# A change to a kernel

A Trainium2 kernel in raw Bass. Each change is traced through the code before it is run; then its result is given, and at the end why.

## The inputs

From the reference program:

~~~python
kernel_name = 'mk_prb_d1_jaxref_r8_5bf8eb'
_drawn_inputs = setup_inputs
def setup_inputs(seed: int=0):
    np.random.seed(seed)
    _w = jnp.asarray
    def _L0_attn_setup():
        import jax, jax.numpy as jnp
        import numpy as np
        import math
        HIDDEN = 256
        NUM_HEADS = 16
        HEAD_SIZE = HIDDEN // NUM_HEADS
        BATCH = 2
        SEQ = 256
        key = jax.random.key(seed)
        k_x, k_wq, k_bq, k_wo, k_bo = jax.random.split(key, 5)
        scale_in = 1.0 / math.sqrt(HIDDEN)
        return {'x': jax.random.normal(k_x, (BATCH, SEQ, HIDDEN), dtype=jnp.float32), 'Wqkv': jax.random.normal(k_wq, (HIDDEN, 3 * HIDDEN), dtype=jnp.float32) * scale_in, 'bqkv': jax.random.normal(k_bq, (3 * HIDDEN,), dtype=jnp.float32) * 0.01, 'Wo': jax.random.normal(k_wo, (HIDDEN, HIDDEN), dtype=jnp.float32) * scale_in, 'bo': jax.random.normal(k_bo, (HIDDEN,), dtype=jnp.float32) * 0.01}
    _L0_attn_in = _L0_attn_setup()
    def _L0_ffn_setup():
        import jax, jax.numpy as jnp
        import numpy as np
        _FP8_DTYPE = jnp.float8_e4m3fn
        _FP8_MAX = 448.0
        key = jax.random.key(seed)
        k_x, k_w = jax.random.split(key)
        B, S, IN, OUT = (2, 1024, 256, 256)
        x = jax.random.normal(k_x, (B, S, IN), dtype=jnp.float32)
        w_f32 = jax.random.normal(k_w, (OUT, IN), dtype=jnp.float32) * 0.02
        weight = w_f32.astype(_FP8_DTYPE)
        weight_scale = jnp.asarray(1.5, dtype=jnp.float32)
        input_scale = jnp.asarray(0.75, dtype=jnp.bfloat16)
        return {'x': x, 'weight': weight, 'weight_scale': weight_scale, 'input_scale': input_scale}
    _L0_ffn_in = _L0_ffn_setup()
    _d = {'L0_attn_x': _L0_attn_in['x'], 'L0_attn_Wqkv': _L0_attn_in['Wqkv'], 'L0_attn_bqkv': _L0_attn_in['bqkv'], 'L0_attn_Wo': _L0_attn_in['Wo'], 'L0_attn_bo': _L0_attn_in['bo'], 'L0_ffn_weight': _L0_ffn_in['weight'], 'L0_ffn_weight_scale': _L0_ffn_in['weight_scale'], 'L0_ffn_input_scale': _L0_ffn_in['input_scale']}
    _x0 = _d['L0_attn_x']
    _d['L0_attn_x'] = jax.random.normal(jax.random.fold_in(jax.random.key(seed), 1), (8, 256, 256), dtype=_x0.dtype)
    del _x0
    return _d
def setup_inputs(seed=0):
    import zlib
    import numpy as np
    out = dict(_drawn_inputs(seed))
    spreads = {}
    factors = {'L0_attn_bqkv': 5.51, 'L0_attn_bo': 6.672}
    for name, (base, spread) in spreads.items():
        noise = np.random.default_rng([zlib.crc32(name.encode()), seed]).standard_normal(out[name].shape)
        drawn = base * np.exp(spread * noise) if base else spread * noise
        out[name] = jnp.asarray(drawn.astype(out[name].dtype))
    for name, factor in factors.items():
        out[name] = (out[name] * factor).astype(out[name].dtype)
    return out
~~~

## The kernel

This version passes the check below. Parts that the changes do not touch are left out, as marked.

~~~python
from contextlib import ExitStack
import concourse.bass as bass
from concourse import mybir
ALU = mybir.AluOpType
ACT = mybir.ActivationFunctionType
AX_X = mybir.AxisListType.X
BF16 = mybir.dt.bfloat16
FP16 = mybir.dt.float16
F32 = mybir.dt.float32
I32 = mybir.dt.int32
U8 = mybir.dt.uint8
U16 = mybir.dt.uint16
P = 128
B = 8
S = 256
D = 256
H = 16
HD = D // H
TB = S // P
KT = D // P
HALF = H // 2
SLOTS = 6
EPS = 1e-5
SCALE = HD ** -0.5
MASKED = -10000.0 / SCALE
FP8_MAX = 448.0
PARTS = 3
Q_ROWS = (0, 0, 1, 0, 1, 2)
K_ROWS = (0, 1, 0, 2, 1, 0)
BLOCKS = len(Q_ROWS)
PROD = HD * BLOCKS
STACKS = 3
FIXED_ROWS = 32
ROW_MAX = PROD
ROW_MASK = PROD + PARTS
MB = 5
MASK_ROWS = -(-P // MB)
K_SOFT = PROD + PARTS
K_MAX = ROW_MASK + MASK_ROWS
G = 2.0 ** 24
MASK_C = 16.0
NVC = HD + 1
USES = {
# ... lines 44 to 46 left out
EARLY = B - 2
USES_BEFORE = {"A": [("k", 0), ("k", 1)], "B": [("xT", 0), ("q", 0), ("xT", 1), ("q", 1), ("v", 0)]}
FIRST, LAST = -1, B + 1
class Step:
    def __init__(self, n):
        self.n, self.like, self.par = n, n, n % 2
    def has(self, off):
        return 0 <= self.like + off < B
    def uses(self, bank):
        uses = [(who, off) for who, off in USES[bank]
                if self.has(off) and (who, self.like + off) not in USES_BEFORE[bank]]
        if bank == "A" and self.like == EARLY + 1:
            uses.remove(("max_h1", 0))
        return uses
    def does(self, name):
        return name in [who for bank in "AB" for who, _ in self.uses(bank)]
    def use_before(self, bank, name):
        uses = self.uses(bank)
        at = [who for who, _ in uses].index(name)
        if at:
            return uses[at - 1][0], self.n + uses[at - 1][1]
        for back in range(1, self.like - FIRST + 1):
            uses = Step(self.n - back).uses(bank)
            if uses:
                return uses[-1][0], self.n - back + uses[-1][1]
        return USES_BEFORE[bank][-1]
def all_steps(eng, run):
    for n in range(FIRST, LAST + 1):
        run(Step(n))
def wait(eng, sem, value):
    if value > 0:
        eng.wait_ge(sem, value)
def build(nc, x, wqkv, bqkv, wo, bo, w8, w8_scale, in_scale, out):
    ctx = ExitStack()
    with ctx:
        def sb(name, shape, dt=F32):
            return ctx.enter_context(nc.sbuf_tensor(name, shape, dt))
        def psum(name, shape, dt=F32):
            return ctx.enter_context(nc.psum_tensor(name, shape, dt))
        def sem(name):
            return ctx.enter_context(nc.semaphore(name))
        ident = sb("ident", [P, P])
# ... lines 89 to 91 left out
        fixed_q = sb("fixed_q", [FIXED_ROWS, TB, P], BF16)
        fixed_k = sb("fixed_k", [FIXED_ROWS, TB, P], BF16)
# ... lines 94 to 110 left out
        w8T = sb("w8T", [P, KT, D], BF16)
# ... lines 112 to 114 left out
        inv_in_scale = sb("inv_in_scale", [P, 1])
        ffn_scale = sb("ffn_scale", [P, 1])
        NT = B * TB
        x_all = sb("x_all", [P, NT, D])
        stats = sb("stats", [P, NT, 6])
        mean_var = sb("mean_var", [P, NT, 2])
        var_eps = sb("var_eps", [P, NT])
        std = sb("std", [P, NT])
        rstd0 = sb("rstd0", [P, NT])
        rstd_sq = sb("rstd_sq", [P, NT])
        rstd_e = sb("rstd_e", [P, NT])
        rstd_f = sb("rstd_f", [P, NT])
        rstd = sb("rstd", [P, NT])
# ... lines 128 to 137 left out
        q_stack = sb("q_stack", [P, STACKS, H, S], BF16)
        k_stack = sb("k_stack", [P, STACKS, H, S], BF16)
# ... lines 140 to 157 left out
        ps1 = psum("ps1", [P, 1024])
        ps2 = psum("ps2", [P, 1024])
        pso = psum("pso", [P, 2, 2, S])
        bank = {"A": psum("bankA", [P, 512]), "B": psum("bankB", [P, 512])}
        x_landed = [sem(f"x{g}_landed") for g in range(3)]
        w_landed, bqk_landed, ffn_landed = sem("w_landed"), sem("bqk_landed"), sem("ffn_landed")
        wv_landed, proj_landed = sem("wv_landed"), sem("proj_landed")
        floor_ready = sem("floor_ready")
        const_ready, pool_chain = sem("const_ready"), sem("pool_chain")
        w_ordered = sem("w_ordered")
        init_dve = sem("init_dve")
        bqk_ready, bqk_mm, bqk_col_ready = sem("bqk_ready"), sem("bqk_mm"), sem("bqk_col_ready")
        v_ones_ready = sem("v_ones_ready")
        bias_mm, bv_T_ready, out_bias_ready = sem("bias_mm"), sem("bv_T_ready"), sem("out_bias_ready")
        std_ready = sem("std_ready")
        dve_chain, w8_mm, w8T_ready = sem("dve_chain"), sem("w8_mm"), sem("w8T_ready")
# ... lines 174 to 177 left out
        part2_ready, split_ready = sem("part2_ready"), sem("split_ready")
# ... lines 179 to 195 left out
                "suffix": (masked_ready, 2, 2),
                "o0": (norm_step, 6, 1), "o1": (norm_step, 6, 4),
                "norm_o0": (oT_ready, 2, 1), "norm_o1": (oT_ready, 2, 2),
                "ffn": (y1_ready, 1, 1), "proj": (y_ready, 1, 1)}
        FIXED_DMAS = 2
        BLOCK_DMAS = 2 * BLOCKS
        WARM_UP = 18
        NEG = 4
        CONSTS = 3
        X_GROUPS = ((0, TB), (TB, 2 * TB), (2 * TB, B * TB))
        def stack_full(b):
            turns = b // STACKS
            return 16 * (FIXED_DMAS + BLOCK_DMAS * (turns + 1) + turns)
        def split(eng, b, par, qk):
            j = "qk".index(qk)
            pt, r = parts[qk], rest[qk]
            wait(eng, rest_ready, 2 * b + j + 1)
            eng.tensor_scalar(pt[:, par, 1], r[:], 1.0, 1.0, ALU.mult, ALU.mult).then_inc(part2_ready, 1)
            wait(eng, part2_ready, 2 * b + j + 1)
            for k in range(KT):
                ins = eng.tensor_tensor(pt[:, par, 2, k], r[:, k], pt[:, par, 1, k], ALU.subtract)
            ins.then_inc(split_ready, 1)
        def upper(words):
            return words.bitcast(BF16)[..., 1::2]
        def neg_cols(half, t):
            return upper(neg[:, half, t].rearrange("p r h -> p (r h)"))
# ... lines 222 to 224 left out
        def _(sp):
            def load_x(g):
                lo, hi = X_GROUPS[g]
                sp.dma_start(x_all[:, lo:hi, :], x_tok[:, lo:hi, :]).then_inc(x_landed[g], 16)
            def fixed_in_stack(i):
                for dst, rows in ((k_stack, fixed_k), (q_stack, fixed_q)):
                    sp.dma_start(dst[ROW_MAX:ROW_MAX + FIXED_ROWS, i],
                                 rows[:].rearrange("r t p -> r (t p)").unsqueeze(1).to_broadcast([FIXED_ROWS, H, S])
                                 ).then_inc(stack_landed[i], 16)
# ... lines 234 to 243 left out
            for t, src in ((in_scale_bf[:], in_scale.partition_broadcast(P)),
                           (w8_scale_f[:], w8_scale.partition_broadcast(P)),
                           (w8_raw[:], w8.bitcast(U8).rearrange("(k p) n -> p k n", p=P))):
                sp.dma_start(t, src).then_inc(ffn_landed, 16)
            sp.dma_start(wqkv_sb[:, :, 2 * D:], w_in[:, :, 2 * D:]).then_inc(wv_landed, 16)
            sp.dma_start(bv_all[:], bqkv[2 * D:3 * D].partition_broadcast(P)).then_inc(wv_landed, 16)
            load_x(2)
            sp.dma_start(bo_all[:], bo.partition_broadcast(P)).then_inc(proj_landed, 16)
            sp.dma_start(wo_sb[:], wo.rearrange("(k p) n -> p k n", p=P)).then_inc(proj_landed, 16)
            sp.wait_ge(const_ready, 2)
            def blocks(b, qk, part):
                stack = (q_stack, k_stack)["qk".index(qk)]
                for i, held in enumerate((Q_ROWS, K_ROWS)["qk".index(qk)]):
                    if held == part:
                        sp.dma_start(stack[i:PROD:BLOCKS, b % STACKS].rearrange("d (h o) t -> d h (o t)", o=2),
                                     parts[qk][:, b % 2, part].rearrange("p o t -> p (o t)")
                                     ).then_inc(stack_landed[b % STACKS], 16)
            def to_stack(b):
                if b >= STACKS:
                    sp.wait_ge(ph2_mm, SLOTS * (b - STACKS + 1))
                    sp.dma_start(q_stack[ROW_MAX:ROW_MASK, b % STACKS],
                                 fixed_q[0:PARTS].rearrange("r t p -> r (t p)").unsqueeze(1).to_broadcast([PARTS, H, S])
                                 ).then_inc(stack_landed[b % STACKS], 16)
                for j, qk in enumerate("qk"):
                    sp.wait_ge(part1_ready, 2 * b + j + 1)
                    blocks(b, qk, 0)
                for j, qk in enumerate("qk"):
                    sp.wait_ge(part2_ready, 2 * b + j + 1)
                    blocks(b, qk, 1)
                    sp.wait_ge(split_ready, 2 * b + j + 1)
                    blocks(b, qk, 2)
            def max_to_stack(b, par, half):
                wait(sp, max_rows_ready, 2 * b + half + 1)
                sp.dma_start(q_stack[ROW_MAX:ROW_MASK, b % STACKS, HALF * half:HALF * half + HALF, :],
                             max_rows[:, half, :]).then_inc(max_landed[half], 16)
# ... lines 279 to 288 left out
                if st.does("xT"):
                    to_stack(n + 2)
                if st.has(1):
                    max_to_stack(n + 1, 1 - p, 0)
            fixed_in_stack(0)
            to_stack(0)
            fixed_in_stack(1)
            to_stack(1)
            fixed_in_stack(2)
            all_steps(sp, run)
            for par in range(2):
                sp.wait_ge(out_landed[par], 16 + 16 * B // 2)
        @block.gpsimd
        def _(pool):
            steps = [0]
            def link(ins):
                steps[0] += 1
                ins.then_inc(pool_chain, 1)
                pool.wait_ge(pool_chain, steps[0])
# ... lines 308 to 312 left out
            link(pool.affine_select(out=ident[:], in_=ident[:], compare_op=ALU.not_equal, fill=1.0,
                                    base=0, pattern=[[-1, P]], channel_multiplier=1))
            pool.tensor_copy(ident_bf[:], ident[:]).then_inc(const_ready, 1)
            link(pool.memset(fixed_k[0:PARTS], 1.0))
            link(pool.affine_select(out=fixed_q[:], in_=fixed_q[:], compare_op=ALU.is_ge, fill=G,
                                    base=MB * PARTS, pattern=[[0, TB], [1, P]], channel_multiplier=-MB))
            for j in range(MB):
# ... lines 320 to 324 left out
                if j < MB - 1:
                    link(ins)
            ins.then_inc(const_ready, 1)
            pool.affine_select(out=later[:], in_=later[:], compare_op=ALU.is_gt, fill=0.0,
                               base=0, pattern=[[-1, P]], channel_multiplier=1).then_inc(const_ready, 1)
            link(pool.memset(neg_floor[:], -MASKED))
            pool.affine_select(out=neg_floor[:, TB - 1], in_=neg_floor[:, TB - 1], compare_op=ALU.not_equal,
# ... lines 332 to 350 left out
            def round_x(b, par):
                wait(pool, quant_dve, 4 * b + 4)
                for k in range(KT):
                    ins = pool.tensor_tensor(x_sum[:, k], x_clip[:, par, k], x_big[:, par, k], ALU.add)
                ins.then_inc(quant_pool, 1)
                wait(pool, quant_pool, 2 * b + 1)
                wait(pool, ffn_mm, b - 1)
                for k in range(KT):
                    ins = pool.tensor_tensor(xq[:, par, k], x_sum[:, k], x_big[:, par, k], ALU.subtract)
                ins.then_inc(quant_pool, 1)
            def residual(b):
                wait(pool, y1_ready, b)
                for t in range(TB):
                    ins = pool.tensor_tensor(xb[:, t], x_all[:, TB * b + t, :], out_bias[:], ALU.add)
                ins.then_inc(xb_ready, 1)
            def run(st):
# ... lines 367 to 383 left out
                    causal(n, 5)
                if st.like == 0:
                    residual(1)
            pool.wait_ge(split_ready, 2)
            for qk in "qk":
                split(pool, 1, 1, qk)
            round_x(0, 0)
            pool.wait_ge(out_bias_ready, 1)
            for g in range(3):
                pool.wait_ge(x_landed[g], 16)
            residual(0)
            all_steps(pool, run)
        @block.scalar
        def _(act):
            def square_roots(g):
                lo, hi = X_GROUPS[g]
                act.wait_ge(init_dve, 2 * g + 1)
                act.activation(std[:, lo:hi], var_eps[:, lo:hi], ACT.Sqrt).then_inc(std_ready, 1)
            def exponentials(st, b, i):
                c = SLOTS * b + i
                act.wait_ge(ph2_mm, c + 1)
                wait(act, pv_mm, c - SLOTS + 1)
                ps = ps1 if st.like == B - 1 and i % 2 else ps2
                act.activation(probs[:, i, :], ps[:], ACT.Exp, scale=SCALE).then_inc(exp_done, 1)
            def part1(b, par, qk, bk):
                j = "qk".index(qk)
                act.wait_ge((q_mm, k_mm)[j], b + 1)
                if b >= 2:
                    act.wait_ge(stack_landed[(b - 2) % STACKS], stack_full(b - 2))
                for half in range(2):
                    ins = act.activation(parts[qk][:, par, 0, half, :], bank[bk][:, half * S:half * S + S],
                                         ACT.Identity, bias=bqk_col[:, 2 * half + j:2 * half + j + 1])
                ins.then_inc(part1_ready, 1)
            def values_out(b, par):
                act.wait_ge(v_mm, b + 1)
                wait(act, pv_mm, SLOTS * (b - 1))
                wait(act, suffix_mm, b - 1)
                act.activation(v_sb[:, par, :, :, 0:HD], bank["B"][:].rearrange("p (t h d) -> p t h d", t=TB, h=H),
                               ACT.Copy).then_inc(v_ready, 1)
            def o_out(b, half):
                c = 2 * b + half
                act.wait_ge(pv_mm, SLOTS * b + 3 * half + 3)
                wait(act, o_mm, c - 1)
                act.activation(o_raw[:, half], pso[:, half], ACT.Copy).then_inc(o_raw_ready, 1)
            def oT_out(st, b, half, bk):
                c = 2 * b + half
                act.wait_ge(oT_mm, c + 1)
                wait(act, proj_mm, b - 1)
                src = (ps1[:, 512:512 + S], ps2[:, 0:S])[half] if st.like == B else bank[bk][:, 0:S]
                act.activation(oT[:, 1 - st.par, half], src, ACT.Copy).then_inc(oT_ready, 1)
            def max_out(b, par, half, bk):
                c = 2 * b + half
                act.wait_ge(neg_step, NEG * c + NEG)
                wait(act, masked_ready, 2 * (b - 1))
                act.activation(e_sb[:, par, :, HALF * half:HALF * half + HALF], e_arg[:, half], ACT.Exp,
                               scale=SCALE).then_inc(e_ready, 1)
                act.wait_ge(max_mm, c + 1)
                wait(act, max_landed[half], 16 * b)
                src = bank[bk].ap() if bk else ps1[:]
                act.activation(max_rows[:, half, :], src.bitcast(BF16)[0:PARTS * HALF, 0:S],
                               ACT.Copy).then_inc(max_rows_ready, 1)
            def xT_out(b, par):
                act.wait_ge(xT_mm, b + 1)
                wait(act, v_mm, b - 1)
                wait(act, quant_dve, 4 * (b - 2) + 1)
                act.activation(xT[:, par], bank["B"][:].rearrange("p (k s) -> p k s", k=KT), ACT.Copy).then_inc(xT_ready, 1)
            def no_next_batch(st):
                n = st.n
                exponentials(st, n, 0)
                exponentials(st, n, 1)
                o_out(n - 1, 1)
                oT_out(st, n - 1, 0, "A")
                for i in range(2, SLOTS):
                    exponentials(st, n, i)
                o_out(n, 0)
                oT_out(st, n - 1, 1, "A")
            def run(st):
# ... lines 461 to 481 left out
                if st.has(0):
                    exponentials(st, n, 3)
                if st.does("v"):
                    values_out(n + 1, 1 - p)
                if st.has(0):
                    o_out(n, 0)
                if st.has(1):
                    max_out(n + 1, 1 - p, 0, "B")
                if st.has(0):
                    exponentials(st, n, 4)
                if st.has(-1):
                    oT_out(st, n - 1, 1, "A")
                if st.has(0) and st.has(1):
# ... lines 495 to 508 left out
                    square_roots(1)
                    act.wait_ge(bqk_col_ready, 1)
                part1(b, b, "q", "B")
                part1(b, b, "k", "A")
            act.wait_ge(v_ones_ready, 1)
            values_out(0, 0)
            square_roots(2)
            all_steps(act, run)
        @block.vector
        def _(dve):
            steps = [0]
            def link(ins, s=dve_chain):
                steps[0] += 1
                ins.then_inc(s, 1)
                dve.wait_ge(s, steps[0])
            def moments(lo, hi):
                for t in range(lo, hi):
                    ins = dve.bn_stats(stats[:, t, :], x_all[:, t, :])
                return ins
            def variances(g):
                lo, hi = X_GROUPS[g]
                for t in range(lo, hi):
                    ins = dve.bn_aggr(mean_var[:, t, :], stats[:, t, :])
                link(ins)
                dve.tensor_scalar(var_eps[:, lo:hi], mean_var[:, lo:hi, 1], EPS, None, ALU.add).then_inc(init_dve, 1)
            def inverse_std(g):
                lo, hi = X_GROUPS[g]
                dve.wait_ge(std_ready, g + 1)
                link(dve.reciprocal(rstd0[:, lo:hi], std[:, lo:hi]))
                link(dve.tensor_tensor(rstd_sq[:, lo:hi], rstd0[:, lo:hi], rstd0[:, lo:hi], ALU.mult))
                link(dve.tensor_tensor(rstd_e[:, lo:hi], rstd_sq[:, lo:hi], var_eps[:, lo:hi], ALU.mult))
                link(dve.tensor_scalar(rstd_f[:, lo:hi], rstd_e[:, lo:hi], -0.5, 1.5, ALU.mult, ALU.add))
                dve.tensor_tensor(rstd[:, lo:hi], rstd0[:, lo:hi], rstd_f[:, lo:hi], ALU.mult).then_inc(init_dve, 1)
                dve.wait_ge(init_dve, 2 * g + 2)
            def normalise(b, par):
                wait(dve, xT_mm, b - 1)
                for t in range(TB):
                    i = TB * b + t
                    ins = dve.tensor_scalar(xn[:, par, t, :], x_all[:, i, :],
                                            mean_var[:, i, 0:1], rstd[:, i:i + 1],
                                            ALU.subtract, ALU.mult)
                ins.then_inc(xn_ready, 1)
            def scales():
                dve.wait_ge(ffn_landed, 3 * 16)
                link(dve.tensor_copy(in_scale_f[:], in_scale_bf[:]))
                dve.tensor_tensor(ffn_scale[:], in_scale_f[:], w8_scale_f[:], ALU.mult)
                link(dve.reciprocal(inv_in_scale[:], in_scale_f[:]))
            def fp8_weight_fields():
                link(dve.tensor_copy(w8_wide[:], w8_raw[:]))
                dve.tensor_scalar(w8_mag[:], w8_wide[:], 0x7F, 7, ALU.bitwise_and, ALU.logical_shift_left)
                link(dve.tensor_scalar(w8_sign[:], w8_wide[:], 0x80, 8, ALU.bitwise_and, ALU.logical_shift_left))
            def fp8_weight():
                link(dve.tensor_tensor(w8_bits[:], w8_mag[:], w8_sign[:], ALU.bitwise_or))
                dve.tensor_scalar(w8_bf[:], w8_bits[:].bitcast(FP16), 256.0, None, ALU.mult).then_inc(w8_ready, 1)
            def clip_x(b, par):
                dve.wait_ge(xT_ready, b + 1)
                dve.tensor_scalar(x_over[:], xT[:, par], inv_in_scale[:, 0:1], FP8_MAX,
                                  ALU.mult, ALU.min).then_inc(quant_dve, 1)
                dve.wait_ge(quant_dve, 4 * b + 1)
                wait(dve, quant_pool, 2 * (b - 1))
                dve.tensor_scalar(x_clip[:, par], x_over[:], -FP8_MAX, None, ALU.max).then_inc(quant_dve, 1)
            def magnitude_x(b, par):
                dve.wait_ge(quant_dve, 4 * b + 2)
                dve.tensor_scalar(x_exp[:].bitcast(I32), x_clip[:, par].bitcast(I32), 0x7F800000, None,
                                  ALU.bitwise_and).then_inc(quant_dve, 1)
                dve.wait_ge(quant_dve, 4 * b + 3)
                dve.tensor_scalar(x_big[:, par], x_exp[:], 2.0 ** -6, 1.5 * 2.0 ** 20, ALU.max, ALU.mult).then_inc(quant_dve, 1)
            def maxima(st, b, i):
                half, j = i // 3, i % 3
                dve.wait_ge(ph1_mm, SLOTS * b + i + 1)
                ps = ps2 if st.like == FIRST and i % 2 else ps1
                if j == 0:
                    src, dst = ps[:].rearrange("p (h s) -> p h s", h=HALF), row_max[:, half, 0, :]
                else:
                    src, dst = ps[:].rearrange("p (h s) -> p h s", h=4), row_max[:, half, 1, 4 * j - 4:4 * j]
                dve.tensor_reduce(dst, src, AX_X, ALU.max).then_inc(max_done, 1)
            def negate_and_split(b, half):
                c = 2 * b + half
                at = NEG * c
                dve.wait_ge(max_done, SLOTS * b + 3 * half + 3)
                wait(dve, e_ready, c - 1)
                wait(dve, max_mm, c - 1)
                dve.scalar_tensor_tensor(out=neg[:, half, :, 0, :], in0=row_max[:, half], scalar=-1.0,
                                         in1=neg_floor[:], op0=ALU.mult, op1=ALU.min).then_inc(neg_step, 1)
                dve.wait_ge(neg_step, at + 1)
                dve.tensor_tensor(neg[:, half, :, 1, :], neg[:, half, :, 0, :], upper(neg[:, half, :, 0, :]),
                                  ALU.subtract).then_inc(neg_step, 1)
                dve.tensor_scalar(e_arg[:, half], neg[:, half, :, 0, :], MASKED, 0.0, ALU.add, ALU.min).then_inc(neg_step, 1)
                dve.wait_ge(neg_step, at + 2)
                dve.tensor_tensor(neg[:, half, :, 2, :], neg[:, half, :, 1, :], upper(neg[:, half, :, 1, :]),
                                  ALU.subtract).then_inc(neg_step, 1)
            def rest1(b, par, qk, bk):
                j = "qk".index(qk)
                dve.wait_ge(part1_ready, 2 * b + j + 1)
                wait(dve, split_ready, 2 * (b - 1) + j + 1)
                for half in range(2):
                    ins = dve.scalar_tensor_tensor(out=rest[qk][:, half, :], in0=bank[bk][:, half * S:half * S + S],
                                                   scalar=bqk_col[:, 2 * half + j:2 * half + j + 1],
                                                   in1=parts[qk][:, par, 0, half, :], op0=ALU.add, op1=ALU.subtract)
                ins.then_inc(rest_ready, 1)
            def masked_part(b, par):
                dve.wait_ge(e_ready, 2 * b + 2)
                wait(dve, norm_step, 3 * (2 * b - 1) + 1)
                dve.tensor_tensor(o_masked[:, :, :, HD], e_sb[:, par], masked_keys[:].unsqueeze(2).to_broadcast([P, TB, H]),
                                  ALU.mult).then_inc(masked_ready, 1)
                dve.wait_ge(suffix_mm, b + 1)
                dve.tensor_tensor(o_masked[:].rearrange("p t h d -> p (t h) d")[:, :, 0:HD],
                                  bank["B"][:].rearrange("p (h d) -> p h d", d=HD),
                                  e_sb[:, par].rearrange("p t h -> p (t h)").unsqueeze(2).to_broadcast([P, TB * H, HD]),
                                  ALU.mult).then_inc(masked_ready, 1)
            def sum_o(st, b, half, bk):
                c = 2 * b + half
                dve.wait_ge(o_mm, c + 1)
                dve.wait_ge(masked_ready, 2 * b + 2)
                src = ps1[:, 0:512] if st.like == B else bank[bk][:]
                dve.tensor_tensor(o_sum[:, half].rearrange("p (t h) d -> p t h d", t=TB),
                                  src.rearrange("p (t h d) -> p t h d", t=TB, h=HALF)[:, :, :, 0:NVC],
                                  o_masked[:, :, HALF * half:HALF * half + HALF, :], ALU.add).then_inc(norm_step, 1)
            def divide_o(b, half):
                c = 2 * b + half
                dve.wait_ge(norm_step, 3 * c + 1)
                dve.reciprocal(o_den[:, half, :], o_sum[:, half, :, HD]).then_inc(norm_step, 1)
                dve.wait_ge(norm_step, 3 * c + 2)
                wait(dve, oT_mm, c - 1)
                dve.tensor_tensor(o_tok[:, half].rearrange("p t (h d) -> p (t h) d", d=HD), o_sum[:, half, :, 0:HD],
                                  o_den[:, half].unsqueeze(2).to_broadcast([P, H, HD]),
                                  ALU.mult).then_inc(norm_step, 1)
            def add_up(st, b, par):
                dve.wait_ge(proj_mm, b + 1)
                wait(dve, out_landed[par], 8 * (b - par) + 16)
                src = pso[:, 0] if st.like == B + 1 else bank["A"][:].rearrange("p (t d) -> p t d", t=TB)
                dve.tensor_tensor(y[:, par], src, y1[:, par], ALU.add).then_inc(y_ready, 1)
            def run(st):
# ... lines 642 to 646 left out
                if st.has(1):
                    maxima(st, n + 1, 0)
                if st.does("max_h1"):
                    negate_and_split(n, 1)
                if st.has(1):
                    maxima(st, n + 1, 1)
                if st.like == FIRST:
                    dve.wait_ge(w8_mm, 1)
                    dve.tensor_copy(w8T[:], pso[:, 0, 1].bitcast(BF16).rearrange("p (k o) -> p k o", k=KT)).then_inc(w8T_ready, 1)
                    magnitude_x(0, 0)
                if st.has(1) and FIRST < st.like < EARLY:
                    clip_x(n + 1, 1 - p)
                if st.has(1):
                    maxima(st, n + 1, 2)
                if st.does("xT"):
                    rest1(n + 2, p, "q", "B")
# ... lines 663 to 678 left out
                if st.has(0):
                    dve.wait_ge(ffn_mm, n + 1)
                    dve.wait_ge(xb_ready, n + 1)
                    dve.scalar_tensor_tensor(out=y1[:, p], in0=bank["A"][:].rearrange("p (t d) -> p t d", t=TB),
                                             scalar=ffn_scale[:, 0:1], in1=xb[:], op0=ALU.mult, op1=ALU.add).then_inc(y1_ready, 1)
                if st.has(1):
                    maxima(st, n + 1, 4)
                if st.has(0):
                    masked_part(n, p)
                if st.like == FIRST:
                    dve.wait_ge(bias_mm, 2)
                    dve.wait_ge(proj_landed, 2 * 16)
                    dve.tensor_tensor(out_bias[:], pso[:, 1, 0], bo_all[:], ALU.add).then_inc(out_bias_ready, 1)
                if st.has(1):
                    maxima(st, n + 1, 5)
                if st.like == FIRST:
                    inverse_std(2)
                    normalise(2, 0)
                if st.like == EARLY:
                    negate_and_split(n + 1, 1)
                if st.has(0):
                    sum_o(st, n, 0, "B")
                    divide_o(n, 0)
            for g in range(2):
                dve.wait_ge(x_landed[g], 16)
                link(moments(*X_GROUPS[g]))
                variances(g)
# ... lines 706 to 710 left out
                                    bqk_row[:].rearrange("m (h d) -> m d h", d=HD)).then_inc(bqk_ready, 1)
            dve.wait_ge(bqk_mm, 1)
            dve.tensor_copy(bqk_col[:], ps1[:, 0:2 * KT]).then_inc(bqk_col_ready, 1)
            scales()
            fp8_weight_fields()
            dve.wait_ge(bqk_col_ready, 1)
            at, last = X_GROUPS[2]
            rest1(0, 0, "q", "B")
            split(dve, 0, 0, "q")
            rest1(0, 0, "k", "A")
            split(dve, 0, 0, "k")
            dve.wait_ge(x_landed[2], 16)
            moments(at, at + 5)
            rest1(1, 1, "q", "B")
            moments(at + 5, at + 8)
            rest1(1, 1, "k", "A")
            fp8_weight()
            dve.wait_ge(bias_mm, 1)
            dve.tensor_copy(bv_T[:], pso[:, 0, 0].rearrange("p (k m) -> p k m", k=KT)).then_inc(bv_T_ready, 1)
            link(moments(at + 8, last))
            variances(2)
            dve.wait_ge(const_ready, CONSTS)
            link(dve.tensor_reduce(row_number[:], later[:], AX_X, ALU.add))
            for t in range(TB):
                ins = dve.tensor_scalar(masked_keys[:, t:t + 1], row_number[:], -1.0, float(S - 1 - P * t), ALU.mult, ALU.add)
            link(ins)
            dve.wait_ge(floor_ready, 1)
            clip_x(0, 0)
            all_steps(dve, run)
        @block.tensor
        def _(pe):
            def take(st, bk, name):
                if st is None:
                    before = taken[bk][-1] if taken[bk] else None
                    taken[bk].append((name, sum(who == name for who, _ in taken[bk])))
                else:
                    before = st.use_before(bk, name)
                if before:
                    who, b = before
                    s, per_batch, count = read[who]
                    pe.wait_ge(s, per_batch * b + count)
                return bank[bk]
            taken = {"A": [], "B": []}
            def phase1(st, b, par, i):
# ... lines 755 to 758 left out
                    wait(pe, max_done, c - 1)
                else:
                    ps = ps1
                    wait(pe, max_done, c)
                if i == 0:
                    pe.wait_ge(stack_landed[b % STACKS], stack_full(b))
                if j == 0:
                    for h in range(HALF):
                        hh = HALF * half + h
                        mm = pe.matmul(ps[:, h * P:h * P + P], q_stack[0:K_MAX, b % STACKS, hh, 0:P],
                                       k_stack[0:K_MAX, b % STACKS, hh, 0:P], start=True, stop=True)
                else:
                    for h in range(4):
# ... lines 772 to 824 left out
            def transpose_x(st, b, par):
                pe.wait_ge(xn_ready, b + 1)
                dst = take(st, "B", "xT")
                for k in range(KT):
                    for t in range(TB):
                        mm = pe.transpose(dst[:, k * S + t * P:k * S + t * P + P], xn[:, par, t, k * P:k * P + P], ident[:])
                mm.then_inc(xT_mm, 1)
            def project_qk(st, b, par, qk, bk):
                j = "qk".index(qk)
                pe.wait_ge(xT_ready, b + 1)
                dst = take(st, bk, qk)
                for m in range(KT):
                    for k in range(KT):
                        col = j * D + m * P
                        mm = pe.matmul(dst[:, m * S:m * S + S], wqk_sb[:, k, col:col + P], xT[:, par, k, :],
                                       start=(k == 0), stop=(k == KT - 1))
                mm.then_inc((q_mm, k_mm)[j], 1)
            def tokens_by(dst, lhsT, rhs):
                for t in range(TB):
                    for k in range(KT):
                        mm = pe.matmul(dst[:, t * D:t * D + D], lhsT[:, k, t * P:t * P + P], rhs[:, k, :],
                                       start=(k == 0), stop=(k == KT - 1))
                return mm
            def project_v(st, b, par):
                pe.wait_ge(xT_ready, b + 1)
                tokens_by(take(st, "B", "v"), xT[:, par], wqkv_sb[:, :, 2 * D:]).then_inc(v_mm, 1)
            def transpose_max(st, b, half, bk):
                pe.wait_ge(neg_step, NEG * (2 * b + half) + NEG)
                dst = take(st, bk, f"max_h{half}").ap().bitcast(BF16)
                for t in range(TB):
                    mm = pe.transpose(dst[0:PARTS * HALF, t * P:t * P + P],
                                      neg_cols(half, t), ident_bf[:])
                mm.then_inc(max_mm, 1)
            def suffix(st, b, par):
                pe.wait_ge(v_ready, b + 1)
                dst = take(st, "B", "suffix")
                w = H * HD
                pe.matmul(dst[:, 0:w], later[:], v_sb[:, par, 0, :, 0:HD], start=True, stop=False)
                pe.matmul(dst[:, 0:w], ones[:], v_sb[:, par, 1, :, 0:HD], start=False, stop=True)
                pe.matmul(dst[:, w:2 * w], later[:], v_sb[:, par, 1, :, 0:HD], start=True, stop=True).then_inc(suffix_mm, 1)
            def transpose_o(st, b, half, bk):
                pe.wait_ge(o_raw_ready, 2 * b + half + 1)
                dst = ps1[:, 0:512] if st.like == B else take(st, bk, f"o{half}")
                for t in range(TB):
                    for g in range(2):
                        at = (2 * t + g) * P
                        mm = pe.transpose(dst[:, at:at + P], o_raw[:, half, g, t * P:t * P + P], ident[:])
                mm.then_inc(o_mm, 1)
            def transpose_norm_o(st, b, half):
                pe.wait_ge(norm_step, 3 * (2 * b + half) + 3)
                dst = (ps1[:, 512:1024], ps2[:, 0:512])[half] if st.like == B else take(st, "A", f"norm_o{half}")
                for t in range(TB):
                    mm = pe.transpose(dst[:, t * P:t * P + P], o_tok[:, half, t, :], ident[:])
                mm.then_inc(oT_mm, 1)
# ... lines 879 to 891 left out
            def transpose_max_early(b):
                pe.wait_ge(neg_step, NEG * (2 * b + 1) + NEG)
                dst = ps1[:].bitcast(BF16)
                for t in range(TB):
                    mm = pe.transpose(dst[0:PARTS * HALF, t * P:t * P + P],
                                      neg_cols(1, t), ident_bf[:])
                mm.then_inc(max_mm, 1)
            def bias_product():
                pe.wait_ge(bv_T_ready, 1)
                pe.wait_ge(proj_landed, 2 * 16)
                for k in range(KT):
                    mm = pe.matmul(pso[:, 1, 0], bv_T[:, k], wo_sb[:, k], start=(k == 0), stop=(k == KT - 1))
                mm.then_inc(bias_mm, 1)
            pe.wait_ge(const_ready, 1)
            for _ in range(WARM_UP):
                pe.transpose(ps1[:, 0:P], ident[:], ident[:])
            transpose_x(None, 0, 0)
            pe.wait_ge(bqk_ready, 1)
            pe.transpose(ps1[:, 0:2 * KT], bqk_ordered[:], ident[0:2 * KT, 0:2 * KT]).then_inc(bqk_mm, 1)
            pe.wait_ge(w_ordered, 1)
            for b in range(2):
                if b > 0:
# ... lines 914 to 923 left out
            for k in range(KT):
                for o in range(KT):
                    mm = pe.transpose(pso[:, 0, 1].bitcast(BF16)[:, k * D + o * P:k * D + o * P + P], w8_bf[:, o, k * P:k * P + P], ident_bf[:])
            mm.then_inc(w8_mm, 1)
            pe.wait_ge(const_ready, CONSTS)
            def last_step(st):
                n, p = st.n, st.par
                before = Step(n - 1)
                project_o(before, n - 2, 0)
                values(st, n - 1, 1 - p, SLOTS - 1)
                transpose_norm_o(st, n - 1, 0)
                transpose_o(st, n - 1, 1, None)
                project_o(before, n - 2, 1)
                project_o(st, n - 1, 0)
                transpose_norm_o(st, n - 1, 1)
                project_o(st, n - 1, 1)
# ... lines 940 to 1017 left out
_INS = ["L0_attn_x", "L0_attn_Wqkv", "L0_attn_bqkv", "L0_attn_Wo", "L0_attn_bo", "L0_ffn_weight",
        "L0_ffn_weight_scale", "L0_ffn_input_scale"]
def kernel(**inputs):
# ... lines 1021 to 1026 left out
    for name in _INS:
        a = _np.ascontiguousarray(inputs[name])
        arrays[f"in_{name}_dram"] = a
        args.append(nc.dram_tensor(f"in_{name}_dram", a.shape, _mybir.dt.from_np(a.dtype), kind="ExternalInput").ap())
    args.append(nc.dram_tensor("out_0_dram", (B, S, D), _mybir.dt.float32, kind="ExternalOutput").ap())
# ... lines 1032 to 1035 left out
~~~

## The check

Each version is built for the chip and then run in the instruction-level simulator with its race detector on. The run must end, and the outputs must be finite and agree with the reference within bounds. A version can fail by a data race, a semaphore race, a deadlock, NaN or inf, wrong values, a read of memory that it has not written, or a refusal by the build. The simulator fills memory that was never written with NaN and refuses most reads of bytes that still belong to an earlier tile.

## Change 1, to the kernel above

~~~diff
--- before.py
+++ after.py
@@ -25,6 +25,7 @@
 MASKED = -10000.0 / SCALE
 FP8_MAX = 448.0
 PARTS = 3
+ACT_TILES = (5 * TB, B * TB)
 Q_ROWS = (0, 0, 1, 0, 1, 2)
 K_ROWS = (0, 1, 0, 2, 1, 0)
 BLOCKS = len(Q_ROWS)
@@ -118,6 +119,9 @@
         x_all = sb("x_all", [P, NT, D])
         stats = sb("stats", [P, NT, 6])
         mean_var = sb("mean_var", [P, NT, 2])
+        act_mean = sb("act_mean", [P, NT])
+        act_sum = sb("act_sum", [P, NT])
+        act_out = sb("act_out", [P, NT - ACT_TILES[0], D])
         var_eps = sb("var_eps", [P, NT])
         std = sb("std", [P, NT])
         rstd0 = sb("rstd0", [P, NT])
@@ -163,6 +167,8 @@
         w_landed, bqk_landed, ffn_landed = sem("w_landed"), sem("bqk_landed"), sem("ffn_landed")
         wv_landed, proj_landed = sem("wv_landed"), sem("proj_landed")
         floor_ready = sem("floor_ready")
+        fixed_k_copied, fixed_q_copied = sem("fixed_k_copied"), sem("fixed_q_copied")
+        act_means, act_squares, act_moments = sem("act_means"), sem("act_squares"), sem("act_moments")
         const_ready, pool_chain = sem("const_ready"), sem("pool_chain")
         w_ordered = sem("w_ordered")
         init_dve = sem("init_dve")
@@ -199,13 +205,14 @@
                 "ffn": (y1_ready, 1, 1), "proj": (y_ready, 1, 1)}
         FIXED_DMAS = 2
         BLOCK_DMAS = 2 * BLOCKS
-        WARM_UP = 18
+        WARM_UP = 13
         NEG = 4
         CONSTS = 3
-        X_GROUPS = ((0, TB), (TB, 2 * TB), (2 * TB, B * TB))
+        X_GROUPS = ((0, TB), (TB, 3 * TB), (3 * TB, B * TB))
         def stack_full(b):
             turns = b // STACKS
-            return 16 * (FIXED_DMAS + BLOCK_DMAS * (turns + 1) + turns)
+            fixed = 0 if b % STACKS == 1 else FIXED_DMAS
+            return 16 * (fixed + BLOCK_DMAS * (turns + 1) + turns)
         def split(eng, b, par, qk):
             j = "qk".index(qk)
             pt, r = parts[qk], rest[qk]
@@ -247,7 +254,6 @@
                 sp.dma_start(t, src).then_inc(ffn_landed, 16)
             sp.dma_start(wqkv_sb[:, :, 2 * D:], w_in[:, :, 2 * D:]).then_inc(wv_landed, 16)
             sp.dma_start(bv_all[:], bqkv[2 * D:3 * D].partition_broadcast(P)).then_inc(wv_landed, 16)
-            load_x(2)
             sp.dma_start(bo_all[:], bo.partition_broadcast(P)).then_inc(proj_landed, 16)
             sp.dma_start(wo_sb[:], wo.rearrange("(k p) n -> p k n", p=P)).then_inc(proj_landed, 16)
             sp.wait_ge(const_ready, 2)
@@ -292,7 +298,7 @@
                     max_to_stack(n + 1, 1 - p, 0)
             fixed_in_stack(0)
             to_stack(0)
-            fixed_in_stack(1)
+            load_x(2)
             to_stack(1)
             fixed_in_stack(2)
             all_steps(sp, run)
@@ -387,10 +393,16 @@
             pool.wait_ge(split_ready, 2)
             for qk in "qk":
                 split(pool, 1, 1, qk)
+            pool.wait_ge(split_ready, 4)
+            for h in range(0, H, 4):
+                ins = pool.tensor_copy(k_stack[ROW_MAX:ROW_MAX + FIXED_ROWS, 1, h:h + 4],
+                                       fixed_k[:].rearrange("r t p -> r (t p)").unsqueeze(1).to_broadcast([FIXED_ROWS, 4, S]))
+            ins.then_inc(fixed_k_copied, 1)
+            pool.wait_ge(fixed_k_copied, 1)
             round_x(0, 0)
             pool.wait_ge(out_bias_ready, 1)
-            for g in range(3):
-                pool.wait_ge(x_landed[g], 16)
+            pool.wait_ge(x_landed[0], 16)
+            pool.wait_ge(x_landed[1], 16)
             residual(0)
             all_steps(pool, run)
         @block.scalar
@@ -431,17 +443,33 @@
                 wait(act, proj_mm, b - 1)
                 src = (ps1[:, 512:512 + S], ps2[:, 0:S])[half] if st.like == B else bank[bk][:, 0:S]
                 act.activation(oT[:, 1 - st.par, half], src, ACT.Copy).then_inc(oT_ready, 1)
-            def max_out(b, par, half, bk):
+            def floor_out(b, par, half):
                 c = 2 * b + half
                 act.wait_ge(neg_step, NEG * c + NEG)
                 wait(act, masked_ready, 2 * (b - 1))
                 act.activation(e_sb[:, par, :, HALF * half:HALF * half + HALF], e_arg[:, half], ACT.Exp,
                                scale=SCALE).then_inc(e_ready, 1)
+            def rows_out(b, half, bk):
+                c = 2 * b + half
                 act.wait_ge(max_mm, c + 1)
                 wait(act, max_landed[half], 16 * b)
                 src = bank[bk].ap() if bk else ps1[:]
                 act.activation(max_rows[:, half, :], src.bitcast(BF16)[0:PARTS * HALF, 0:S],
                                ACT.Copy).then_inc(max_rows_ready, 1)
+            def max_out(b, par, half, bk):
+                floor_out(b, par, half)
+                rows_out(b, half, bk)
+            def moments():
+                act.wait_ge(x_landed[2], 16)
+                for t in range(*ACT_TILES):
+                    ins = act.activation(act_out[:, t - ACT_TILES[0]], x_all[:, t, :], ACT.Copy, scale=-1.0 / D,
+                                         accum_out=act_mean[:, t:t + 1])
+                ins.then_inc(act_means, 1)
+                act.wait_ge(act_means, 1)
+                for t in range(*ACT_TILES):
+                    ins = act.activation(act_out[:, t - ACT_TILES[0]], x_all[:, t, :], ACT.Square, bias=act_mean[:, t:t + 1],
+                                         accum_out=act_sum[:, t:t + 1])
+                ins.then_inc(act_squares, 1)
             def xT_out(b, par):
                 act.wait_ge(xT_mm, b + 1)
                 wait(act, v_mm, b - 1)
@@ -485,7 +513,12 @@
                     values_out(n + 1, 1 - p)
                 if st.has(0):
                     o_out(n, 0)
-                if st.has(1):
+                if st.like == FIRST:
+                    rows_out(0, 0, "B")
+                    moments()
+                    square_roots(2)
+                    floor_out(0, 0, 0)
+                elif st.has(1):
                     max_out(n + 1, 1 - p, 0, "B")
                 if st.has(0):
                     exponentials(st, n, 4)
@@ -512,7 +545,12 @@
                 part1(b, b, "k", "A")
             act.wait_ge(v_ones_ready, 1)
             values_out(0, 0)
-            square_roots(2)
+            act.wait_ge(const_ready, 2)
+            for h in range(0, H, 4):
+                ins = act.activation(q_stack[ROW_MAX:ROW_MAX + FIXED_ROWS, 1, h:h + 4],
+                                     fixed_q[:].rearrange("r t p -> r (t p)").unsqueeze(1).to_broadcast([FIXED_ROWS, 4, S]),
+                                     ACT.Copy)
+            ins.then_inc(fixed_q_copied, 1)
             all_steps(act, run)
         @block.vector
         def _(dve):
@@ -525,11 +563,21 @@
                 for t in range(lo, hi):
                     ins = dve.bn_stats(stats[:, t, :], x_all[:, t, :])
                 return ins
+            def aggregate(lo, hi):
+                for t in range(lo, hi):
+                    ins = dve.bn_aggr(mean_var[:, t, :], stats[:, t, :])
+                return ins
+            def from_act(lo, hi):
+                dve.wait_ge(act_squares, 1)
+                dve.tensor_scalar(mean_var[:, lo:hi, 0], act_mean[:, lo:hi], -1.0, None, ALU.mult)
+                link(dve.tensor_scalar(mean_var[:, lo:hi, 1], act_sum[:, lo:hi], 1.0 / D, None, ALU.mult))
             def variances(g):
                 lo, hi = X_GROUPS[g]
-                for t in range(lo, hi):
-                    ins = dve.bn_aggr(mean_var[:, t, :], stats[:, t, :])
-                link(ins)
+                if g < 2:
+                    link(aggregate(lo, hi))
+                else:
+                    link(aggregate(lo, ACT_TILES[0]))
+                    from_act(*ACT_TILES)
                 dve.tensor_scalar(var_eps[:, lo:hi], mean_var[:, lo:hi, 1], EPS, None, ALU.add).then_inc(init_dve, 1)
             def inverse_std(g):
                 lo, hi = X_GROUPS[g]
@@ -650,10 +698,6 @@
                     negate_and_split(n, 1)
                 if st.has(1):
                     maxima(st, n + 1, 1)
-                if st.like == FIRST:
-                    dve.wait_ge(w8_mm, 1)
-                    dve.tensor_copy(w8T[:], pso[:, 0, 1].bitcast(BF16).rearrange("p (k o) -> p k o", k=KT)).then_inc(w8T_ready, 1)
-                    magnitude_x(0, 0)
                 if st.has(1) and FIRST < st.like < EARLY:
                     clip_x(n + 1, 1 - p)
                 if st.has(1):
@@ -683,17 +727,21 @@
                                              scalar=ffn_scale[:, 0:1], in1=xb[:], op0=ALU.mult, op1=ALU.add).then_inc(y1_ready, 1)
                 if st.has(1):
                     maxima(st, n + 1, 4)
+                if st.like == 0:
+                    inverse_std(2)
                 if st.has(0):
                     masked_part(n, p)
                 if st.like == FIRST:
                     dve.wait_ge(bias_mm, 2)
                     dve.wait_ge(proj_landed, 2 * 16)
                     dve.tensor_tensor(out_bias[:], pso[:, 1, 0], bo_all[:], ALU.add).then_inc(out_bias_ready, 1)
+                    dve.wait_ge(x_landed[2], 16)
+                    moments(X_GROUPS[2][0], ACT_TILES[0])
                 if st.has(1):
                     maxima(st, n + 1, 5)
                 if st.like == FIRST:
-                    inverse_std(2)
                     normalise(2, 0)
+                    variances(2)
                 if st.like == EARLY:
                     negate_and_split(n + 1, 1)
                 if st.has(0):
@@ -714,28 +762,25 @@
             scales()
             fp8_weight_fields()
             dve.wait_ge(bqk_col_ready, 1)
-            at, last = X_GROUPS[2]
             rest1(0, 0, "q", "B")
             split(dve, 0, 0, "q")
             rest1(0, 0, "k", "A")
             split(dve, 0, 0, "k")
-            dve.wait_ge(x_landed[2], 16)
-            moments(at, at + 5)
+            clip_x(0, 0)
             rest1(1, 1, "q", "B")
-            moments(at + 5, at + 8)
+            fp8_weight()
             rest1(1, 1, "k", "A")
-            fp8_weight()
+            magnitude_x(0, 0)
             dve.wait_ge(bias_mm, 1)
             dve.tensor_copy(bv_T[:], pso[:, 0, 0].rearrange("p (k m) -> p k m", k=KT)).then_inc(bv_T_ready, 1)
-            link(moments(at + 8, last))
-            variances(2)
             dve.wait_ge(const_ready, CONSTS)
             link(dve.tensor_reduce(row_number[:], later[:], AX_X, ALU.add))
             for t in range(TB):
                 ins = dve.tensor_scalar(masked_keys[:, t:t + 1], row_number[:], -1.0, float(S - 1 - P * t), ALU.mult, ALU.add)
             link(ins)
             dve.wait_ge(floor_ready, 1)
-            clip_x(0, 0)
+            dve.wait_ge(w8_mm, 1)
+            dve.tensor_copy(w8T[:], pso[:, 0, 1].bitcast(BF16).rearrange("p (k o) -> p k o", k=KT)).then_inc(w8T_ready, 1)
             all_steps(dve, run)
         @block.tensor
         def _(pe):
@@ -762,6 +807,9 @@
                     wait(pe, max_done, c)
                 if i == 0:
                     pe.wait_ge(stack_landed[b % STACKS], stack_full(b))
+                    if b == 1:
+                        pe.wait_ge(fixed_q_copied, 1)
+                        pe.wait_ge(fixed_k_copied, 1)
                 if j == 0:
                     for h in range(HALF):
                         hh = HALF * half + h
@@ -904,7 +952,7 @@
                 mm.then_inc(bias_mm, 1)
             pe.wait_ge(const_ready, 1)
             for _ in range(WARM_UP):
-                pe.transpose(ps1[:, 0:P], ident[:], ident[:])
+                pe.matmul(ps1[:, 0:P], ident[:], ident[:], start=True, stop=True)
             transpose_x(None, 0, 0)
             pe.wait_ge(bqk_ready, 1)
             pe.transpose(ps1[:, 0:2 * KT], bqk_ordered[:], ident[0:2 * KT, 0:2 * KT]).then_inc(bqk_mm, 1)
~~~

### Trace

1. The hunks in order.
   - `ACT_TILES = (10, 16)`.
   - New SBUF tiles `act_mean`, `act_sum` and `act_out` [P, 6, 256] fp32.
   - Semaphores `fixed_k_copied`, `fixed_q_copied`, `act_means`, `act_squares` and `act_moments`.
   - `WARM_UP` goes 18 to 13. `X_GROUPS` becomes tiles 0-1, 2-5, 6-15. `stack_full` drops the two fixed DMAs when b % 3 == 1.
   - SP: `load_x(2)` moves after `to_stack(0)`, and `fixed_in_stack(1)` goes.
   - Pool: copies `fixed_k` into `k_stack[96:128, 1]` and loses its wait on `x_landed[2]`.
   - Scalar: `max_out` is split in two; `moments` and `square_roots(2)` move into step FIRST; it copies `fixed_q` into `q_stack[96:128, 1]`.
   - Vector: `from_act` is new; the `w8T` copy, `clip_x(0,0)`, `magnitude_x(0,0)`, the group 2 moments, `variances(2)` and `inverse_std(2)` all move.
   - Tensor: waits for the two copies; the warm-up becomes matmuls.

2. Space and operands. `act_out` is 6·256·4 = 6144 bytes per partition, and the two small tiles are 64 bytes each. The total cannot be formed with lines left out. The copies start at partition 96 and cover 32 partitions, bf16 SBUF to SBUF, which suits Pool and Scalar. The warm-up matmul is 128 columns of fp32 into ps1, start and stop set, inside one bank.

3. Stack 1 counts. `stack_full(1)` = 16·(0 + 12·1 + 0) = 192. The DMAs for b=1 are 6 q blocks and 6 k blocks, so 12·16 = 192. For b=4 it is 16·(24+1) = 400: 192 plus 16 for the restored max rows plus 192. Stack 0 at b=0 is 16·14 = 224, with its two fixed DMAs still issued. The counts agree.

4. Are the copied rows complete before they are read? `phase1` for b=1 at i=0 waits `fixed_q_copied` and `fixed_k_copied`. Every later matmul is behind that on the tensor queue. The sources: Scalar waits `const_ready` 2, incremented by the last instruction that builds the fixed tiles. On Pool the last `fixed_k` writer is unlinked, but `link(pool.memset(neg_floor[:], -MASKED))` later waits for a younger Pool instruction, and `pool.wait_ge(split_ready, 4)` needs still younger ones.

5. Could the max rows of b=1, DMAed to `q_stack[96:99, 1]`, meet the Scalar copy? `max_to_stack(1, ...)` waits `max_rows_ready` at 3 or more. Those increments come from Scalar activations younger than the copy, and the Trainium skill's PSUM page states that the Scalar queue is strict FIFO. Closed.

6. Is Pool's missing `x_landed[2]` wait a race? `residual(1)` and `residual(2)` read tiles 2-5, in group 1, waited. `residual(3)` reads tiles 6 and 7 after `wait(pool, y1_ready, 3)`. Vector makes that increment well after its own `dve.wait_ge(x_landed[2], 16)` in FIRST. The order is transitive.

7. Quantisation. `clip_x(0,0)` waits `xT_ready` 1 and raises `quant_dve` to 2; `inv_in_scale` was linked in `scales()`. `magnitude_x(0,0)` waits 2 and 3 and ends at 4, and Pool's `round_x(0,0)` waits 4. The `w8T` copy keeps `w8_mm` 1 ahead of it, with `fp8_weight` issued before.

8. Is there a cycle in FIRST? Scalar runs `rows_out(0,0,"B")` on `max_mm` 1, then `moments()` on `x_landed[2]`, giving `act_means` and `act_squares`. `square_roots(2)` waits `init_dve` 5. Vector runs maxima 5, `normalise(2,0)`, then `variances(2)`, which waits `act_squares` 1 and raises `init_dve` from 4 to 5. Neither needs the later `floor_out(0,0,0)`. In step 0 `inverse_std(2)` waits `std_ready` 3, already on its way. SP issues `load_x(2)` after only `to_stack(0)`. No cycle shows.

9. Scalar values: Copy with scale -1/256 accumulates minus the mean; Square with that bias accumulates the sum of (x - mean)², and `from_act` negates and divides by D. `act.wait_ge(act_means, 1)` orders the bias read and the reuse of `act_out`. Tiles 10-15 are right.

10. Tiles 6-9 go through `stats`. The writer in FIRST is `moments(X_GROUPS[2][0], ACT_TILES[0])`: four `bn_stats`, with the returned instruction neither linked nor given an increment. The reader is `link(aggregate(lo, ACT_TILES[0]))`: four `bn_aggr` of `stats[:, 6..9]`. The removed code had `link(moments(at + 8, last))`, whose wait covered all earlier moments.

11. Does another Vector wait between them supply the order? Three candidates follow.
    - `maxima(st, 0, 5)` waits `ph1_mm` 6. The tensor side waits `max_done` 4 (or 5) for c=5, from maxima issued before the `bn_stats`.
    - `normalise(2,0)` waits `xT_mm` 1, reached in the prologue.
    - `dve.wait_ge(act_squares, 1)` sits in `from_act`, after the aggregate, and Scalar's work does not depend on the `bn_stats` anyway.

    The increments of maxima 5 and `normalise` are not waited on by Vector before the aggregate. No semaphore path exists.

12. Does queue order suffice? The Trainium skill's VectorE page says the DRAIN does not make a same-engine read-after-write safe, and that a semaphore or one intervening Vector op removes the stale read on silicon. Here one reduce and two `tensor_scalar` stand between, so real values would probably be right. The detector asks for an order, though. The printed Vector producers read later (`rest_ready`, `neg_step`, `init_dve`, `dve_chain`) are each followed by a wait, even where other ops intervene. The pair on `stats[:, 6:10]` has none.

13. `from_act` itself: the unlinked write of `mean_var[..., 0]` is followed by a linked younger op, and `init_dve` 6 is waited in `inverse_std(2)`. `normalise(3, ...)` needs `rstd` of tiles 6 and 7; its call lies in left-out lines of `run`, so its place relative to `inverse_std(2)` stays open.

14. Weighing: counts, copies, landing waits and the absence of a cycle hold. The one fault shown by printed lines is the unordered `bn_stats` write and `bn_aggr` read of `stats` tiles 6-9, present on every schedule. The doubt is whether the detector credits the intervening instructions. The forecast is a data race in step FIRST.

Verdict before the run: it fails with a data race (chance of passing: 32 in 100).

### Result

The version failed with a data race.

~~~text
RaceCondition: Single-core race (core 0)
READ(stats) without proper synchronization with prior op WRITE(stats) which is DVE instruction #72, but this READ is only synchronized with DVE instructions through #69.
Prior Instruction I-1275 : DVE BNStats wait:S[x2_landed]>=16 out=[dt.float32@stats_set+36:[[96, 128], [1, 6]]] in=[dt.float32@x_all_set+1536:[[4096, 128], [1, 256]]] 
Current Instruction I-1284 : DVE BNStatsAggregate out=[dt.float32@mean_var_set+12:[[32, 128], [1, 2]]] in=[dt.float32@stats_set+36:[[96, 128], [1, 6]]] 
~~~

## Trying a fix

Step 10 of the trace found this: the BNStats, Vector instruction #72 behind the wait for `x2_landed` at 16, writes `stats` at offset 36, which is tile 6 at six floats a tile. The BNStatsAggregate reads it, synchronized only through #69. `link` around the new `moments` call supplies the wait.

~~~diff
--- before.py
+++ after.py
@@ -737,5 +737,5 @@
                     dve.tensor_tensor(out_bias[:], pso[:, 1, 0], bo_all[:], ALU.add).then_inc(out_bias_ready, 1)
                     dve.wait_ge(x_landed[2], 16)
-                    moments(X_GROUPS[2][0], ACT_TILES[0])
+                    link(moments(X_GROUPS[2][0], ACT_TILES[0]))
                 if st.has(1):
                     maxima(st, n + 1, 5)
~~~

The added increment sits on the last of the four `bn_stats`, and Vector waits for it before maxima 5, so the aggregate of tiles 6 to 9 comes after all four writes. `steps` counts every use of `dve_chain`, so later waits follow, and the wait needs nothing but Vector itself, so no cycle arises. The remaining risk is a hidden second fault, above all the place of `normalise(3, ...)` in the left-out lines against `inverse_std(2)`. A pass is likely. Chance of passing: 82 in 100.

The patched version passed the check.

The run confirms the cause and the one-line patch under this check; the patched version was not run on a chip. It cures the fault: the wait is a real order between the four `bn_stats` and the `bn_aggr`. The wait stands before `maxima` 5, which is earlier than the aggregate needs it. The pass also answers the forecast's worry over `normalise(3, ...)` within the check.

## Why change 1 failed

A read needs a wait that covers its write, or an explicit drain between the two, even on one Vector queue; intervening instructions do not count for the check. The message shows the rule, and the Trainium skill's VectorE page warns that the DRAIN alone does not make such a read safe. Before the change `link(moments(at + 8, last))` stood directly before `variances(2)`.

On a chip. That page also measures that one intervening Vector op removes the stale read. Here `maxima` 5 and two `normalise` ops intervene, so on a chip the values would likely be right and only the checker objects (not run on a chip; `bn_stats` was not among the measured ops).

The trace in hindsight. The forecast was right, by the real cause: steps 10 and 11 decided it, and the patched version, which adds only the missing wait, passes.

Step 11's `max_done` value rested on partly left-out `phase1` lines, and step 13 left the place of `normalise(3, ...)` open. The patched version keeps that order and passes, which settles step 13's doubt as far as the simulator's check goes. The failing run's message settles step 14's doubt about intervening instructions: the detector gives them no credit.

To carry over. When Vector work is moved, check that a wait ahead of each reader still covers its last producer. The increment may sit on that producer or on a younger Vector compute instruction (not on a trailing nop), and the order may also reach Vector through another engine that waited for it; intervening Vector compute instructions alone do not satisfy the race detector.
